# A change to a kernel

A Trainium2 kernel in raw Bass. Each change is traced through the code before it is run; then its result is given, and at the end why.

## The inputs

The reference program's inputs, by name, type and shape:

~~~text
x: float32 [16, 100, 512]
ctx_1024: float32 [16, 722, 512]
mask_BxSxS2_ff0: float32 [16, 100, 722]
g_xattn: float32 [1]
g_ffn: float32 [1]
L0_xattn_Wq: float32 [512, 512]
L0_xattn_bq: float32 [512]
L0_xattn_Wk: float32 [512, 512]
L0_xattn_bk: float32 [512]
L0_xattn_Wv: float32 [512, 512]
L0_xattn_bv: float32 [512]
L0_xattn_Wo: float32 [512, 512]
L0_xattn_bo: float32 [512]
L0_ffn_w1: float32 [8, 512, 1024]
L0_ffn_b1: float32 [8, 1024]
L0_ffn_w2: float32 [8, 1024, 1024]
L0_ffn_b2: float32 [8, 1024]
L0_ffn_w3: float32 [8, 1024, 512]
L0_ffn_b3: float32 [8, 512]
L0_ffn_gate_w: float32 [512, 8]
L0_ffn_gate_b: float32 [8]
~~~

## The kernel

This version passes the check below. Parts that the changes do not touch are left out, as marked.

~~~python
from collections import namedtuple
from contextlib import ExitStack
import numpy as np
import concourse.bass as bass
from concourse import mybir
F32 = mybir.dt.float32
F32R = mybir.dt.float32r
I32 = mybir.dt.int32
U32 = mybir.dt.uint32
ALU = mybir.AluOpType
ACT = mybir.ActivationFunctionType
AX = mybir.AxisListType
P = 128
B, S, D = 16, 100, 512
T = 722
H, HD = 16, 32
# ... lines 17 to 22 left out
TILES = [(0, 121), (121, 121), (242, 120), (362, 120), (482, 120), (602, 120)]
SCALE = float(HD) ** -0.5
EPS = 1e-5
E, HID = 8, 1024
HT = HID // P
BLOCK = 256
# ... lines 29 to 36 left out
ROW = D + 2
# ... lines 38 to 40 left out
TPB = BLOCK // P
BIG = float(np.finfo(np.float32).max)
# ... lines 43 to 49 left out
STEP_EITHER = 10
ROUTE_STEPS = STEP_EITHER + 9
HELD_AFTER = (4, 5)
EARLIER, IN_ALL = 64, 128
Programs = namedtuple("Programs", "gpsimd sync tensor scalar vector routed")
Routed = namedtuple("Routed", "table_step rows_scattered x1_stored spare_filled")
Early = namedtuple("Early", "rows xt h1 h2 w biases b3 weighed_b3 y number weight "
# ... lines 57 to 63 stand in the diff
        def sb(stack, name, shape, dt=F32):
            return stack.enter_context(nc.sbuf_tensor(name, shape, dt))
        def sem(name):
            return top.enter_context(nc.semaphore(name))
# ... lines 68 to 70 left out
        block_expert = sb(top, "block_expert", [1, NSMALL + NBIG], I32)
        block_row = sb(top, "block_row", [1, NSMALL + NBIG], I32)
        shared_from = -(-nc.sbuf_base // 32) * 32
# ... lines 74 to 80 stand in the diff
        block = top.enter_context(nc.Block())
        @block.gpsimd
# ... lines 83 to 110 left out
class Places:
    def __init__(self, nc, start, at=0):
        self.nc, self.start, self.at = nc, start, at
    def go(self, at):
        assert self.at <= at, (self.at, at)
        self.at = at
    def __call__(self, name, shape, dt=F32):
        tensor = self.nc.alloc_sbuf_tensor_at(name, shape, dt, offset=self.start + self.at)
        self.at += -(-int(np.prod(shape[1:])) * 4 // 32) * 32
        return tensor
def early_block(nc, sem, start):
    w = [nc.alloc_sbuf_tensor_at(f"early_w{i + 1}", [P, *W_SHAPES[i]], F32, offset=start + W_AT[2 * i + 1]) for i in range(3)]
    place = Places(nc, start, SMALL_H_END)
    h1 = place("early_h1", [P, HT, BLOCK])
    h2 = place("early_h2", [P, HT, BLOCK])
    xt = place("early_xt", [P, DT, BLOCK])
    assert place.at <= ROWS_AT
    place.go(EARLY_AT)
    rows = place("early_rows", [P, TPB, ROW])
    b3 = place("early_b3", [P, D])
# ... lines 131 to 137 left out
    return Early(rows, xt, h1, h2, w, biases, b3, weighed_b3, y, number, weight,
                 sem("early_rows_loaded"), [[sem(f"early_w{i}_half_{k}_loaded") for k in range(2)] for i in (1, 2, 3)],
# ... lines 140 to 146 left out
    return out[n * S:(n + 1) * S, :] if isinstance(n, int) else out[bass.ds(n * S, S), :]
PROLOGUE = ("K00", "K10", "K20", "K30", "V0", "V1", "K01", "K11", "XT", "K21", "Q", "V2")
# ... lines 149 to 161 stand in the diff
              "K30", "XT", "A2", "Q01", "K11", "K21")
# ... lines 163 to 172 stand in the diff
for body in range(PRO, B + 1):
    _names = {PRO: PROLOGUE, 0: FIRST_BODY, B - 2: LAST_QUERIES, B - 1: LAST_BODY, B: AFTER_LAST
              }.get(body, ODD_BODY if body % 2 else EVEN_BODY)
    for _i, name in enumerate(_names):
        if _i > 0 and (_names[_i - 1], name) in SAME_BANK:
# ... lines 178 to 180 left out
        elif body == PRO and name in ("K20", "K30", "XT", "Q"):
            _bank = 3 if name == "K30" else 2
# ... lines 183 to 189 left out
QUERY_UNITS = [(PRO, "Q")] + [(b, "Q23" if b % 2 else "Q01") for b in range(B - 2)] + [(B - 2, "Q")]
QUERY_TILES = {"Q": range(DT), "Q01": range(0, DT // 2), "Q23": range(DT // 2, DT)}
QUERIES_TO = {u: sum(len(QUERY_TILES[name]) for _, name in QUERY_UNITS[:k]) for k, u in enumerate(QUERY_UNITS)}
def query_unit(b, g):
    if b == 0 or b == B - 1:
        return max(b - 1, PRO), "Q"
    return (b - 2 + b % 2, "Q01") if g < DT // 2 else (b - 1 + b % 2, "Q23")
# ... lines 197 to 199 left out
    units = {0: FIRST_BODY, B - 1: LAST_BODY}.get(body, ODD_BODY if body % 2 else EVEN_BODY)
    return 2 * DT * (body + 1) + [u for u in units if u[0] == "K"].index(f"K{m}{half}")
# ... lines 202 to 208 stand in the diff
    bv_loaded = sem("bv_loaded")
    bq_loaded = sem("bq_loaded")
    small_loaded = sem("small_loaded")
    gates_loaded = sem("gates_loaded")
    raw_loaded = [[sem(f"{w}_loaded_{k}") for k in range(2)] for w in ("wk", "wv")]
# ... lines 214 to 222 left out
    spare_filled = sem("spare_filled")
# ... lines 224 to 238 left out
    xn_ready = sem("xn_ready")
# ... lines 240 to 255 left out
    x2_ready = sem("x2_ready")
    route_step = sem("route_step")
    route_exp = sem("route_exp")
    x2_copied = sem("x2_copied")
    x1_stored = sem("x1_stored")
# ... lines 261 to 266 stand in the diff
    wo_sb = place("wo_sb", [P, DT, D])
    wo_low = nc.alloc_sbuf_tensor_at("wo_low", [P, DT, D], F32R, offset=wo_at)
    o_hl = [place(f"o_{n}", [P, DT, S], F32R) for n in ("high", "low")]
    mask_sb = place("mask_sb", [S, T])
    xn = place("xn", [S, D])
# ... lines 272 to 274 left out
    k_hl = [place(f"k_{n}", [P, DT, T], F32R) for n in ("high", "low")]
# ... lines 276 to 279 left out
    x_ln = place("x_ln", [S, D])
# ... lines 281 to 283 left out
    x2t = place("x2t", [P, DT, S])
# ... lines 285 to 290 left out
    wq_sb = place("wq_sb", [P, DT, D])
    ctx_high_0 = place("ctx_high_0", [P, DT, HALVES[0][1]], F32R)
# ... lines 293 to 298 stand in the diff
    recip = place("recip", [S, HQ])
# ... lines 300 to 305 stand in the diff
    x2 = place("x2", [S, 2, ROW])
    place.go(EARLY_AT)
# ... lines 308 to 310 left out
    xt = place("xt", [P, DT, 2, S])
# ... lines 312 to 318 left out
    gb_sb = place("gb_sb", [S, E])
# ... lines 320 to 328 left out
    before = place("before", [S, S])
# ... lines 330 to 333 left out
    logits = place("logits", [S, E])
    row_max = place("row_max", [S, 1])
    shifted = place("shifted", [S, E])
# ... lines 337 to 343 left out
    row_of = place("row_of", [S, E])
# ... lines 345 to 357 left out
    early_at = place("early_at", [1, 2], I32)
    is_early = place("is_early", [1, E + 1])
# ... lines 360 to 365 stand in the diff
    units_of = table("units_of", [1, E])
    blocks_to = table("blocks_to", [1, 2, E, E])
# ... lines 368 to 379 left out
    def query_places(body, name, m):
        width = S if name == "Q" else 2 * S
        at = (m - QUERY_TILES[name][0]) * width
        parts = [q_t[a][:, m, slot(body + 1), :] if name == "Q" else q_t[a][:, m, :, :].rearrange("p k s -> p (k s)")
                 for a in range(2)]
        return (lambda bank: bank[:, at:at + width]), *parts
    def on_gpsimd(pool):
# ... lines 387 to 415 left out
        made += 1
        pool.wait_ge(route_consts, made)
# ... lines 418 to 428 stand in the diff
            pool.sem_inc(scatter_go, 1)
            for k in range(2):
# ... lines 431 to 437 stand in the diff
        def load_ctx(n, half):
            off, size = HALVES[half]
            src = batch_rows(ctx_in, n).rearrange("(c p) t -> p c t", p=P)
            sp.dma_start(ctx_raw[half][:], src[:, :, off:off + size]).then_inc(ctx_loaded[half], 16)
        def spread(src, rows):
            return src.rearrange("(a n) -> a n", a=1).broadcast_to([rows, src.shape[0]])
        def load_weights(dst, src, loaded, k):
            rows = slice(k * D // 2, (k + 1) * D // 2)
            sp.dma_start(dst[:, 2 * k:2 * k + 2, :],
                         src[rows, :].rearrange("(t p) n -> p t n", p=P)).then_inc(loaded[k], 16)
        def load_first_ctx(k, loaded):
            src = batch_rows(ctx_in, 0).rearrange("(c p) t -> p c t", p=P)
            sp.dma_start(ctx_raw[0][:, 2 * k:2 * k + 2, :], src[:, 2 * k:2 * k + 2, 0:EVEN]).then_inc(loaded, 16)
        load_weights(wo_sb, wk, raw_loaded[0], 0)
        load_first_ctx(0, first_ctx_loaded)
        load_weights(wo_sb, wk, raw_loaded[0], 1)
        load_first_ctx(1, ctx_loaded[0])
        sp.dma_start(bk_sb[:], bk).then_inc(bk_loaded, 16)
        for k in range(2):
            load_weights(wq_sb, wv, raw_loaded[1], k)
        load_ctx(0, 1)
        sp.dma_start(gates_raw[:, 0:1], spread(g_x, P)).then_inc(gates_loaded, 16)
        sp.dma_start(gates_raw[:, 1:2], spread(g_f, P)).then_inc(gates_loaded, 16)
        sp.dma_start(bv_sb[:], spread(bv, TT)).then_inc(bv_loaded, 16)
        sp.dma_start(x_ln[:], x[0]).then_inc(xln_loaded, 16)
        sp.dma_start(bq_sb[:], bq).then_inc(bq_loaded, 16)
# ... lines 464 to 466 left out
        sp.dma_start(wq_sb[:], wq.rearrange("(t p) n -> p t n", p=P)).then_inc(wq_loaded, 16)
        sp.dma_start(mask_sb[:], mask[0]).then_inc(mask_loaded, 16)
        sp.dma_start(wo_sb[:], wo.rearrange("(t p) n -> p t n", p=P)).then_inc(wo_loaded, 16)
# ... lines 470 to 472 left out
        sp.dma_start(gw_sb[:], gw.rearrange("(t p) n -> p t n", p=P)).then_inc(small_loaded, 16)
        sp.dma_start(gb_sb[:], spread(gb, S)).then_inc(small_loaded, 16)
        sp.dma_start(bo_sb[:], spread(bo, S)).then_inc(small_loaded, 16)
        sp.wait_ge(xn_ready, 1)
        sp.dma_start(x_ln[:], x[1]).then_inc(xln_loaded, 16)
        sp.wait_ge(fill_step, 2)
        for t in range(TPB):
            at = slice(t * P, (t + 1) * P)
            sp.dma_start(xs_dram[SPARE_ROW:ROWS, :][at, :], filling[:, 0, :]).then_inc(spare_filled, 16)
            sp.dma_start(out[B * S:, :][at, :], filling[:, 0, 0:D]).then_inc(spare_filled, 16)
        def store(t):
            sp.wait_ge(x1_step, 2 * t + 2)
            sp.dma_start(out_rows(out, t), x_res[:]).then_inc(x1_stored, 16)
            sp.wait_ge(x2_ready, t + 1)
            sp.wait_ge(x1_stored, 16 * t + 16)
        def load_normed(n):
            sp.wait_ge(xn_ready, n)
            sp.dma_start(x_ln[:], batch_rows(x, n)).then_inc(xln_loaded, 16)
# ... lines 491 to 493 left out
        def body(b, t, n, after):
# ... lines 495 to 505 left out
            if n is not None:
                sp.wait_ge(scored, 2 * H * (b + 1))
                sp.dma_start(mask_sb[:], batch_rows(mask, n)).then_inc(mask_loaded, 16)
        def load_early():
# ... lines 510 to 520 left out
            sp.dma_start(early.b3[:], b3[bass.ds(e, 1), :].broadcast_to([P, D])).then_inc(early.b3_loaded, 16)
# ... lines 522 to 540 left out
        sp.wait_ge(spare_filled, 32 * TPB)
    def on_tensor(pe):
# ... lines 543 to 561 left out
        def values(body, i, cs=range(DT)):
# ... lines 563 to 565 left out
            off, rows = TILES[i]
# ... lines 567 to 573 left out
        def transpose_xn(body, n, name="XT"):
            bank, ready = bank_for(body, name)
            pe.wait_ge(xn_ready, n + 1)
            for m in range(DT):
                last = nc.tensor.transpose(bank[:, m * S:(m + 1) * S],
                                           xn[:, m * P:(m + 1) * P], ident[0:S, 0:S])
            last.then_inc(ready, 1)
        def queries(body, name, ms):
            bank, ready = bank_for(body, name, ms[0] == QUERY_TILES[name][0])
            width = S if name == "Q" else 2 * S
            rows = xt[:, :, slot(body + 1), :] if name == "Q" else xt[:].rearrange("p c k s -> p c (k s)")
# ... lines 585 to 593 left out
        def scores(b, g, half):
# ... lines 595 to 600 left out
            for step, (a, c) in enumerate(PRODUCTS):
                for q in range(HQ):
                    rows = slice(q * HD, (q + 1) * HD)
# ... lines 604 to 640 left out
        def transpose_x2(body, t):
            bank, ready = bank_for(body, "X2T")
            pe.wait_ge(x2_ready, t + 1)
            for m in range(DT):
                last = nc.tensor.transpose(bank[:, m * S:(m + 1) * S],
                                           x2[:, 0, m * P:(m + 1) * P], ident[0:S, 0:S])
            last.then_inc(ready, 1)
        def router_logits(body, t):
            bank, ready = bank_for(body, "LG")
            pe.wait_ge(small_loaded, 16 * 3)
            after_unit(body, "X2T")
            for c in range(DT):
                last = nc.tensor.matmul(bank[0:S, 0:E], x2t[:, c, :], gw_sb[:, c, :],
                                        start=(c == 0), stop=(c == DT - 1))
            last.then_inc(ready, 1)
        def count_pairs(body, t):
            bank, ready = bank_for(body, "CNT")
            pe.wait_ge(route_step, ROUTE_STEPS * t + STEP_EITHER)
# ... lines 659 to 753 left out
        def body(b, odd, t, n):
# ... lines 755 to 771 left out
            after_unit(b, "V5")
            attend(b, b, odd, 0)
            transpose_probs(b, 4)
            if odd:
                queries(b, "Q23", (2,))
                transpose_probs(b, 5)
                queries(b, "Q23", (3,))
                transpose_probs(b, 6)
                keys(b, n, 0, 0)
            else:
                keys(b, n, 0, 0)
                transpose_probs(b, 5)
                keys(b, n, 1, 0, FRONT)
# ... lines 785 to 794 stand in the diff
            transpose_probs(b, 8)
            keys(b, n, *((1, 0) if odd else (0, 1)))
            transpose_probs(b, 9)
            m = 0 if odd else 1
            keys(b, n, m, 1, FRONT)
# ... lines 800 to 807 stand in the diff
            scores(b, 3, 1)
            attend(b, b, odd, 2)
# ... lines 810 to 814 left out
            else:
                name = "Q01" if b < B - 2 else "Q"
# ... lines 817 to 928 left out
    def on_scalar(act):
# ... lines 930 to 944 left out
        def rstd_start(which, n):
            act.wait_ge(ln_step[which], LN_STEPS * n + 2)
            nc.scalar.activation(rstd[:, which, 0:1], moments[:, which, 1:2], ACT.Ln,
                                 bias=eps[0:S, 0:1]).then_inc(ln_log[which], 1)
            act.wait_ge(ln_log[which], 2 * n + 1)
            nc.scalar.activation(rstd[:, which, 1:2], rstd[:, which, 0:1], ACT.Exp,
                                 scale=-0.5).then_inc(ln_log[which], 1)
# ... lines 952 to 958 left out
        def copy_transposed(body, name, dst):
            bank, done = take(body, name)
            nc.scalar.activation(dst, bank[:, 0:DT * S].rearrange("p (m s) -> p m s", m=DT),
                                 ACT.Copy).then_inc(done, 1)
# ... lines 963 to 972 left out
        def exps(b, h):
# ... lines 974 to 976 left out
            nc.scalar.activation(p, p, ACT.Exp, bias=neg_max[:, h:h + 1], scale=-1.0,
                                 accum_out=exp_sum[:, h:h + 1]).then_inc(probs_ready, 1)
# ... lines 979 to 982 left out
        def second_copy(t):
            act.wait_ge(x2_ready, t + 1)
            if t > 0:
                act.wait_ge(rows_scattered, 32 * t)
            nc.scalar.activation(x2[:, 1, 0:D], x2[:, 0, 0:D], ACT.Copy).then_inc(x2_copied, 1)
        def route_exps(t):
            act.wait_ge(route_step, ROUTE_STEPS * t + 2)
            nc.scalar.activation(gates[:, 0, :], shifted[:], ACT.Exp,
                                 accum_out=row_sum[:, 0:1]).then_inc(route_exp, 1)
# ... lines 992 to 994 left out
        def first_body():
# ... lines 996 to 1042 left out
            queries_high(b, "Q01")
# ... lines 1044 to 1051 left out
        def body(b, odd, t, n):
            half_used(b - 1, "K30" if b == 1 else "V2")
# ... lines 1054 to 1065 left out
            rstd_start(1, t)
            half_used(b, "V5")
            ctx_high(n, 2)
            ctx_high(n, 3)
            exps(b, 4)
            recip_copy(b, 0)
# ... lines 1072 to 1077 stand in the diff
                queries_high(b, "Q23")
                copy_probs(b, 6)
                keys_high(b, n, 0, 0)
            else:
                keys_high(b, n, 0, 0)
                copy_probs(b, 5)
                exps(b, 7)
# ... lines 1085 to 1109 stand in the diff
            exps(b, 13)
            if not odd:
                queries_high(b, "Q01" if b < B - 2 else "Q")
# ... lines 1113 to 1210 left out
        nc.scalar.activation(bq_sb[:], bq_sb[:], ACT.Copy, scale=SCALE).then_inc(bq_scaled, 1)
# ... lines 1212 to 1218 left out
    def on_vector(dve):
# ... lines 1220 to 1223 left out
        def held():
            dve.sem_inc(waits_carried, 1)
# ... lines 1226 to 1232 left out
        def ln_apply(which, n, src, dst, done):
            r = rstd[:, which, :]
            dve.wait_ge(ln_log[which], 2 * n + 2)
            dve.wait_ge(ln_step[which], LN_STEPS * n + 3)
            nc.vector.scalar_tensor_tensor(r[:, 3:4], r[:, 1:2], r[:, 1:2], r[:, 2:3],
                                           ALU.mult, ALU.mult).then_inc(ln_step[which], 1)
            dve.wait_ge(ln_step[which], LN_STEPS * n + 4)
            scale = (SCALE, 1.0)[which]
            nc.vector.tensor_scalar(r[:, 4:5], r[:, 3:4], -0.5 * scale, 1.5 * scale, ALU.mult, ALU.add
                                    ).then_inc(ln_step[which], 1)
            dve.wait_ge(ln_step[which], LN_STEPS * n + 5)
            nc.vector.tensor_tensor(r[:, 5:6], r[:, 4:5], r[:, 1:2], ALU.mult).then_inc(ln_step[which], 1)
            dve.wait_ge(ln_step[which], LN_STEPS * n + 6)
            nc.vector.tensor_scalar(dst, src, moments[:, which, 0:1], r[:, 5:6],
                                    ALU.subtract, ALU.mult).then_inc(done, 1)
        def norm_in(n):
            dve.wait_ge(xln_loaded, 16 * n + 16)
            ln_stats(0, n, x_ln[:])
        def ctx_low(n, piece):
# ... lines 1252 to 1254 left out
            nc.vector.tensor_tensor(ctx_t[1][half][:, at, :], ctx_raw[half][:, at, :],
                                    ctx_t[0][half][:, at, :].bitcast(F32), ALU.subtract).then_inc(ctx_lo, 1)
        def keys_low(body, n, m, half):
            bank, done = take(body, f"K{m}{half}")
            off, size = HALVES[half]
            dve.wait_ge(k_hi, keys_to(body, m, half))
            nc.vector.scalar_tensor_tensor(k_hl[1][:, m, off:off + size], bank[:, 0:size],
                                           bk_sb[:, m:m + 1], k_hl[0][:, m, off:off + size].bitcast(F32),
                                           ALU.add, ALU.subtract).then_inc(done, 1)
        def values_out(body, odd, i):
            bank, done = take(body, f"V{i}")
            rows = TILES[i][1]
            nc.vector.tensor_tensor(v_sb[odd][0:rows, i, :], bank[0:rows, :], bv_sb[0:rows, :],
                                    ALU.add).then_inc(done, 1)
# ... lines 1269 to 1276 left out
        def score(b, g, half):
# ... lines 1278 to 1281 left out
            for q in range(HQ):
                h = HQ * g + q
                nc.vector.tensor_tensor_reduce(
                    out=probs_of(b, g)[:, q, at], in0=score_bank[q][0:S, 0:size], in1=mask_sb[:, at],
                    scale=-1.0, scalar=BIG, op0=ALU.add, op1=ALU.min,
                    accum_out=half_max[:, half, h:h + 1]).then_inc(scored, 1)
# ... lines 1288 to 1299 left out
        def scale_o(body, b, g):
            bank, done = take(body, f"A{g}")
            dve.wait_ge(r_copied, DT * b + g + 1)
            nc.vector.tensor_tensor(o_t[:, g, :], bank[:, 0:S], r_sb[:], ALU.mult).then_inc(done, 1)
            if g >= DT - 2:
# ... lines 1305 to 1309 left out
                nc.vector.tensor_tensor(o_hl[1][:, gs, :], o_t[:, gs, :], o_hl[0][:, gs, :].bitcast(F32),
                                        ALU.subtract).then_inc(o_split, 1)
        def residual(body, t):
            bank, done = take(body, "Y")
            nc.vector.tensor_tensor(xn[:], bank[0:S, :], bo_sb[:], ALU.add).then_inc(done, 1)
        def residual_add(body, t):
# ... lines 1316 to 1318 left out
            nc.vector.scalar_tensor_tensor(x_res[:], xn[:], gate_x[0:S, 0:1], x_res[:],
                                           ALU.mult, ALU.add).then_inc(x1_step, 2)
            dve.wait_ge(x1_step, 2 * t + 2)
            ln_stats(1, t, x_res[:])
        def norm_out(t):
            if t > 0:
                dve.wait_ge(rows_scattered, 32 * t)
            ln_apply(1, t, x_res[:], x2[:, 0, 0:D], x2_ready)
        def route_then(t, k, ins):
            ins.then_inc(route_step, 1)
# ... lines 1329 to 1342 stand in the diff
            route_then(t, 4, nc.vector.tensor_scalar(gates[:, 1, :], gates[:, 0, :], row_sum[:, 1:2], None, ALU.mult))
            route_then(t, 5, nc.vector.max(top_gate[:], gates[:, 1, :]))
            route_then(t, 6, nc.vector.max_index(top_id[:], top_gate[:], gates[:, 1, :]))
            route_then(t, 7, nc.vector.tensor_copy(top_idf[:], top_id[:, 0:2]))
            for k in range(2):
                route_then(t, 8 + k, nc.vector.tensor_scalar(chosen[:, k, :], expert_id[:], top_idf[:, k:k + 1],
# ... lines 1349 to 1365 stand in the diff
        def aim(t):
            k = STEP_EITHER + 5
            for j in range(2):
                route_then(t, k + 1 + j, nc.vector.tensor_tensor(row_pick[:, j, :], row_of[:], chosen[:, j, :], ALU.mult))
            route_then(t, k + 3, nc.vector.reduce_sum(row_f[:], row_pick[:], AX.X))
            route_then(t, k + 4, nc.vector.tensor_copy(pair_row[:], row_f[:]))
        def pick_early():
# ... lines 1373 to 1379 left out
            def down(ap, n):
                return ap.rearrange("p (a o) -> p a o", o=1).broadcast_to([1, ap.shape[1], n])
            then(nc.vector.tensor_tensor(rows_of[:], next_row[0:1, :], region_row[:], ALU.subtract))
# ... lines 1383 to 1386 left out
            also(nc.vector.tensor_scalar(early_at[:, 1:2], early_id[:], float(REGION), None, ALU.mult))
            then(nc.vector.tensor_scalar(is_early[:, 0:E], expert_id[0:1, :], early_id[:, 0:1], None, ALU.is_equal))
            also(nc.vector.scalar_tensor_tensor(limits[:, :, 0:TPB], down(is_early[:, 0:E], TPB), FAR,
                                                limits[:, :, 0:TPB], ALU.mult, ALU.add))
            also(nc.vector.scalar_tensor_tensor(limits[:, :, MAXB:MAXB + 1], down(is_early[:, 0:E], 1), FAR,
                                                limits[:, :, MAXB:MAXB + 1], ALU.mult, ALU.add))
            also(nc.vector.tensor_scalar(early_first[:], is_early[:, 0:1], float(BLOCK), None, ALU.mult))
            then(nc.vector.tensor_tensor(early_shift[:], is_early[:, 1:E + 1], is_early[:, 0:E], ALU.subtract))
# ... lines 1395 to 1457 left out
        def wo_lower():
            dve.wait_ge(wo_split, 1)
            nc.vector.tensor_tensor(wo_low[:], wo_sb[:], wo_high[:].bitcast(F32), ALU.subtract).then_inc(wo_split, 1)
        def first_body():
# ... lines 1462 to 1488 left out
            norm_in(2)
            keys_low(b, n, 2, 0)
            ln_apply(0, 2, x_ln[:], xn[:], xn_ready)
            recips(b, 2)
            keys_low(b, n, 0, 1)
            score(b, 3, 0)
            keys_low(b, n, 3, 0)
            score(b, 3, 1)
            scale_o(b, b, 2)
            queries_low(b, "Q01")
            wo_lower()
            keys_low(b, n, 1, 1)
            recips(b, 3)
            keys_low(b, n, 2, 1)
        def body(b, odd, t, n):
            dve.wait_ge(mask_loaded, 16 * b + 16)
            score(b, 0, 0)
            keys_low(b, b, 3, 1)
# ... lines 1507 to 1515 left out
            score(b, 1, 0)
            values_out(b, odd, 5)
# ... lines 1518 to 1549 stand in the diff
            place(b, t)
# ... lines 1551 to 1556 stand in the diff
            if not odd:
                queries_low(b, "Q01" if b < B - 2 else "Q")
            values_out(b, 1 - odd, 2)
            if odd:
                keys_low(b, n, 1, 1)
            keys_low(b, n, 2, 1)
            recips(b, 3)
        def last_body(b):
# ... lines 1565 to 1568 left out
            keys_low(b, b, 3, 1)
# ... lines 1570 to 1592 left out
            scale_o(b, b, 2)
            logits_out(b, t)
# ... lines 1595 to 1602 stand in the diff
            scale_o(b + 1, b, 3)
            residual(b + 1, b)
            residual_add(b + 1, b)
            norm_out(b)
# ... lines 1607 to 1614 stand in the diff
            hi, lo = (wk_hl, wv_hl)[w]
            at = slice(2 * k, 2 * k + 2)
            nc.vector.tensor_tensor(lo[:, at, :], (wo_sb, wq_sb)[w][:, at, :], hi[:, at, :].bitcast(F32),
                                    ALU.subtract).then_inc(w_lo, 1)
# ... lines 1619 to 1626 left out
        keys_low(PRO, 0, 0, 0)
        keys_low(PRO, 0, 1, 0)
        ctx_low(0, 2)
        ctx_low(0, 3)
        keys_low(PRO, 0, 2, 0)
        keys_low(PRO, 0, 3, 0)
        norm_in(0)
        dve.wait_ge(bv_loaded, 16)
        values_out(PRO, 0, 0)
        ln_apply(0, 0, x_ln[:], xn[:], xn_ready)
        values_out(PRO, 0, 1)
        for m in range(DT - 1):
            keys_low(PRO, 0, m, 1)
# ... lines 1640 to 1661 left out
def experts(nc, sem, start, banks, ident, block_expert, block_row,
# ... lines 1663 to 1667 left out
    first_loaded = [sem(f"first_w1_half_{k}_loaded") for k in range(2)]
# ... lines 1669 to 1707 left out
    at = [start + a for a in W_AT]
    h_at = at[-1]
    def placed(name, shape, dt, offset):
        return nc.alloc_sbuf_tensor_at(name, shape, dt, offset=offset)
# ... lines 1712 to 1738 left out
        at = i if ahead else len(AHEAD) + i
# ... lines 1740 to 1745 left out
        which, k, of_next = IN_BLOCK[i - STAGES]
# ... lines 1747 to 1752 left out
    def on_sync(sp):
# ... lines 1754 to 1756 left out
        def load_chunk(n, e, i, ahead=False):
# ... lines 1758 to 1764 left out
            rows, _, kt = chunk_source(which, k)
# ... lines 1766 to 1775 left out
        def load_rows(n, e, row):
            if not (isinstance(n, int) and n == 0):
                sp.wait_ge(h1_gelu, HT * (n - 1) + 1)
                sp.sem_inc(small_go, 1)
# ... lines 1780 to 1790 left out
        def load_b3(n, e):
            sp.wait_ge(y_weighed, NSMALL + TPB * n)
            sp.dma_start(b3_sb[:], b3[bass.ds(e, 1), :].broadcast_to([P, D])).then_inc(b3_loaded, 16)
# ... lines 1794 to 1808 left out
        def load_small_rows(j):
# ... lines 1810 to 1813 left out
            sp.dma_start(xs_sb[:, j % 2, :], xs_dram[bass.ds(row, P), :]).then_inc(small_xs_loaded[j % 2], 16)
# ... lines 1815 to 1821 left out
        def load_small_b3(j, e):
            if j > 0:
                sp.wait_ge(b3_weighed, j)
            sp.dma_start(b3_sb[:], b3[bass.ds(e, 1), :].broadcast_to([P, D])).then_inc(b3_loaded, 16)
# ... lines 1826 to 1873 left out
        e, row = expert(0), first_row_of(0)
# ... lines 1875 to 1883 left out
    def on_gpsimd(pool):
        def go():
            pool.sem_inc(pool_go, 1)
# ... lines 1887 to 1898 left out
        def add_rows(n):
            for t in range(TPB):
# ... lines 1901 to 1905 left out
                nc.gpsimd.indirect_dma_start(
                    out=out, out_offset=bass.IndirectOffsetOnAxis(ap=number[:, t:t + 1], axis=0),
                    in_=y_sb[:, t, :], in_offset=None, compute_op=ALU.add).then_inc(rows_added, 16)
# ... lines 1909 to 1915 left out
        def add_small(j):
# ... lines 1917 to 1921 left out
            nc.gpsimd.indirect_dma_start(
                out=out, out_offset=bass.IndirectOffsetOnAxis(ap=number[:, t:t + 1], axis=0),
                in_=y_sb[:, t, :], in_offset=None, compute_op=ALU.add).then_inc(rows_added, 16)
        def early_add(t):
# ... lines 1926 to 1928 left out
            nc.gpsimd.indirect_dma_start(
                out=out, out_offset=bass.IndirectOffsetOnAxis(ap=early.number[:, t:t + 1], axis=0),
                in_=early.y[:, t, :], in_offset=None, compute_op=ALU.add).then_inc(early.rows_added, 16)
        pool.wait_ge(early.rows_loaded, 16)
        nc.gpsimd.tensor_copy(early.number[:], early.rows[:, :, D].bitcast(U32)).then_inc(early.carried, 1)
        nc.gpsimd.tensor_copy(early.weight[:], early.rows[:, :, D + 1]).then_inc(early.carried, 1)
        pool.wait_ge(early.carried, 2)
        pool.wait_ge(routed.x1_stored, 16 * B)
        pool.wait_ge(routed.spare_filled, 32 * TPB)
# ... lines 1938 to 2107 left out
        which, k, _ = (AHEAD if ahead else IN_BLOCK)[i]
# ... lines 2109 to 2204 left out
    def on_vector(dve):
        def chunk_low(n, i, ahead=False):
# ... lines 2207 to 2209 left out
            nc.vector.tensor_tensor(lo, src, hi.bitcast(F32), ALU.subtract).then_inc(chunk_lo[which], 1)
        def rows_low(n):
            for t in range(TPB):
# ... lines 2213 to 2215 left out
                nc.vector.tensor_tensor(xs_t[1][:, :, at], src, xs_t[0][:, :, at].bitcast(F32),
                                        ALU.subtract).then_inc(xs_lo, 1)
        def split_tile(n, layer, m):
# ... lines 2219 to 2223 left out
            nc.vector.tensor_tensor(lo, gelu[:, m % 2, :], hi.bitcast(F32), ALU.subtract).then_inc(lo_done, 1)
# ... lines 2225 to 2230 left out
        def results(n):
            for t in range(TPB):
# ... lines 2233 to 2235 left out
                nc.vector.scalar_tensor_tensor(y_sb[:, t, :], y_bank[t][:], weight[:, t:t + 1], weighed_b3[:, t, :],
                                               ALU.mult, ALU.add).then_inc(y_weighed, 1)
# ... lines 2238 to 2263 left out
        def small_result(j):
# ... lines 2265 to 2269 left out
            nc.vector.scalar_tensor_tensor(y_sb[:, t, :], small_y_bank(j)[:], weight[:, t:t + 1], weighed_b3[:, t, :],
                                           ALU.mult, ALU.add).then_inc(y_weighed, 1)
        def early_b3():
            dve.wait_ge(early.b3_loaded, 16)
            dve.wait_ge(early.second, HT)
            for t in range(TPB):
                nc.vector.tensor_scalar(early.weighed_b3[:, t, :], early.b3[:], early.rows[:, t, D + 1:D + 2], None,
                                        ALU.mult).then_inc(early.b3_weighed, 1)
        def early_result(t):
            dve.wait_ge(early.b3_weighed, TPB)
            dve.wait_ge(early.y_ready, t + 1)
            nc.vector.scalar_tensor_tensor(early.y[:, t, :], y_bank[t][:], early.rows[:, t, D + 1:D + 2],
                                           early.weighed_b3[:, t, :], ALU.mult, ALU.add).then_inc(early.y_weighed, 1)
        def second_low(j, ks):
            for k in ks:
                dve.wait_ge(chunk_hi[1], HT * j + k + 1)
                nc.vector.tensor_tensor(w_hl[1][1][:, k, :], stage[:, k % STAGES, :], w_hl[1][0][:, k, :].bitcast(F32),
                                        ALU.subtract).then_inc(chunk_lo[1], 1)
# ... lines 2288 to 2290 left out
        def split_first(j, m):
# ... lines 2292 to 2294 left out
            nc.vector.tensor_tensor(small_h1[1][:, m, :], gelu[:, m % 2, 0:P], small_h1[0][:, m, :].bitcast(F32),
                                    ALU.subtract).then_inc(small_h1_lo, 1)
# ... lines 2297 to 2331 left out
        with dve.Fori(0, NBIG - 1) as n:
# ... lines 2333 to 2335 left out
_INS = ["x", "ctx_1024", "mask_BxSxS2_ff0", "g_xattn", "g_ffn",
        "L0_xattn_Wq", "L0_xattn_bq", "L0_xattn_Wk", "L0_xattn_bk", "L0_xattn_Wv", "L0_xattn_bv",
        "L0_xattn_Wo", "L0_xattn_bo", "L0_ffn_w1", "L0_ffn_b1", "L0_ffn_w2", "L0_ffn_b2",
        "L0_ffn_w3", "L0_ffn_b3", "L0_ffn_gate_w", "L0_ffn_gate_b"]
# ... lines 2340 to 2342 left out
def kernel(**inputs):
# ... lines 2344 to 2346 left out
    arrays, args = {}, []
    for name in _INS:
        a = np.asarray(inputs[name])
        a = np.ascontiguousarray(a.T if name in _TRANSPOSED else a)
        if name in _COLUMNS_FIRST:
            a = np.ascontiguousarray(np.swapaxes(a, -1, -2))
        if name in _BY_PARTITION:
# ... lines 2354 to 2359 stand in the diff
    return r.results[0]["out_0"][:B * S].reshape(B, S, D)
~~~

## The check

Each version is built for the chip and then run in the instruction-level simulator with its race detector on. The run must end, and the outputs must be finite and agree with the reference within bounds. A version can fail by a data race, a semaphore race, a deadlock, NaN or inf, wrong values, a read of memory that it has not written, or a refusal by the build. The simulator fills memory that was never written with NaN and refuses most reads of bytes that still belong to an earlier tile.

## Change 1, to the kernel above

~~~diff
--- before.py
+++ after.py
@@ -57,7 +57,7 @@
                    "rows_loaded w_loaded bias_loaded b3_loaded transposed copied first raw first_gelu second second_gelu "
                    "y_ready b3_weighed y_weighed carried rows_added")
 def build(nc, x, ctx_in, mask, g_x, g_f, wq, bq, wk, bk, wv, bv, wo, bo,
-          w1, b1, w2, b2, w3, b3, gw, gb, out):
+          w1, b1, w2, b2, w3, b3, gw, gb, gw_rows, out):
     xs_dram = nc.dram_tensor("expert_in_rows", [ROWS, ROW], F32, kind="Internal").ap()
     top = ExitStack()
     with top:
@@ -74,7 +74,7 @@
         sb(top, "shared", [P, (nc.sbuf_top - shared_from) // 4])
         early = early_block(nc, sem, shared_from)
         first = attention(nc, sem, shared_from, bank_rows, banks, ident, block_expert, block_row, early,
-                          xs_dram, x, ctx_in, mask, g_x, g_f, wq, bq, wk, bk, wv, bv, wo, bo, gw, gb, out,
+                          xs_dram, x, ctx_in, mask, g_x, g_f, wq, bq, wk, bk, wv, bv, wo, bo, gw, gb, gw_rows, out,
                           w1, b1, w2, b2, w3, b3)
         then = experts(nc, sem, shared_from, banks, ident, block_expert, block_row,
                        xs_dram, w1, b1, w2, b2, w3, b3, out, first.routed, early)
@@ -149,13 +149,13 @@
 TAIL = ("A3", "Y", "X2T", "LG", "CNT")
 AFTER_LAST = ("Y", "A3", "X2T", "LG", "CNT")
 EVEN_BODY = ("K31", "A3", "V3", "Y", "V4",
-             "V5", "V0", "A0", "K00", "K10", "X2T",
-             "K20", "LG", "A1", "V1", "K01", "K11",
-             "XT", "K30", "CNT", "A2", "Q01", "V2", "K21")
+             "V5", "V0", "A0", "K00", "K10",
+             "XT", "K20", "A1", "V1", "K01", "K11",
+             "K30", "CNT", "A2", "Q01", "V2", "K21")
 ODD_BODY = ("K31", "A3", "V3", "Y", "V4",
-            "V5", "V0", "A0", "Q23", "K00", "X2T",
-            "K20", "LG", "A1", "V1", "K10", "K01",
-            "XT", "K30", "CNT", "A2", "V2", "K11", "K21")
+            "V5", "V0", "A0", "Q23", "K00",
+            "XT", "K20", "A1", "V1", "K10", "K01",
+            "K30", "CNT", "A2", "V2", "K11", "K21")
 FIRST_BODY = ("K31", "V3", "V4", "V5",
               "V0", "A0", "V1", "K00", "XS",
               "K10", "A1", "V2", "K20", "K01",
@@ -163,10 +163,12 @@
 LAST_QUERIES = tuple("Q" if u == "Q01" else u for u in EVEN_BODY if u != "XT")
 LAST_BODY = ("K31", "A3", "V3", "Y", "V4", "V5",
              "A0", "A1", "X2T", "A2", "LG", "CNT")
+IN_ROWS = B - 2
+ROUTER_SLOTS = 4
 LAST_TURNS = LAST_BODY.index("A0")
 PRO = -1
 RUN_UP = 15
-SAME_BANK = {("LG", "A1"), ("CNT", "A2"), ("XT", "A2")}
+SAME_BANK = {("CNT", "A2"), ("XT", "A2")}
 ALL_UNITS = {}
 FILLS = [0, 0, 0, 0]
 _next = 0
@@ -202,7 +204,7 @@
 def slot(b):
     return (b + 1) % 2
 def attention(nc, sem, shared_from, bank_rows, banks, ident, block_expert, block_row, early,
-              xs_dram, x, ctx_in, mask, g_x, g_f, wq, bq, wk, bk, wv, bv, wo, bo, gw, gb, out,
+              xs_dram, x, ctx_in, mask, g_x, g_f, wq, bq, wk, bk, wv, bv, wo, bo, gw, gb, gw_rows, out,
               w1, b1, w2, b2, w3, b3):
     score_bank, pt_bank, unit_bank = banks[0:4], banks[4:6], banks[6:8] + banks[0:2]
     bk_loaded = sem("bk_loaded")
@@ -261,6 +263,10 @@
     scatter_go = sem("scatter_go")
     rows_scattered = sem("rows_scattered")
     table_step = sem("table_step")
+    router_loaded = [sem(f"router_slot_{k}_loaded") for k in range(ROUTER_SLOTS)]
+    router_dot = sem("router_dot")
+    biased_step = sem("biased_step")
+    router_go = sem("router_go")
     early_step = sem("early_step")
     place = Places(nc, shared_from)
     wo_at = shared_from + place.at
@@ -293,6 +299,7 @@
     over_queries = Places(nc, shared_from, W_AT[5])
     more_probs = over_queries("more_probs", [S, HQ, T])
     assert over_queries.at <= place.at
+    dot_rows = place("dot_rows", [S, D])
     place.go(H_AT)
     probs = place("probs", [S, HQ, T])
     recip_sum = place("recip_sum", [S, HQ, HD])
@@ -300,6 +307,7 @@
     place.go(SMALL_H_END)
     v_even = place("v_even", [TT, NT, D])
     ctx_high_1 = place("ctx_high_1", [P, DT, HALVES[1][1]], F32R)
+    filling_at = shared_from + place.at
     filling = place("filling", [P, 1, ROW])
     place.go(ROWS_AT)
     x_res = place("x_res", [S, D])
@@ -360,6 +368,8 @@
     early_shift = place("early_shift", [1, E])
     early_first = place("early_first", [1, 1])
     blocks_of = place("blocks_of", [1, 2, E + 1])
+    router_rows = [place(f"router_rows_{k}", [S, D]) for k in range(ROUTER_SLOTS - 1)]
+    router_rows.append(nc.alloc_sbuf_tensor_at("router_rows_last", [S, D], F32, offset=filling_at))
     assert shared_from + place.at <= nc.sbuf_top, place.at
     table = Places(nc, shared_from, H_AT)
     over = table("over", [1, E, MAXB + MAXPAIRS])
@@ -418,11 +428,20 @@
         nc.gpsimd.affine_select(out=up_to[:], in_=up_to[:], compare_op=ALU.is_ge, fill=0.0,
                                 base=0, pattern=[[1, E], [-1, E]], channel_multiplier=0).then_inc(route_consts, 1)
         assert made + 1 == ROUTE_CONSTS
+        def load_router(e):
+            k = e % ROUTER_SLOTS
+            pool.dma_start(router_rows[k][:], gw_rows[e:e + 1, :].broadcast_to([S, D])
+                           ).then_inc(router_loaded[k], 16)
         for e in range(E):
             pool.wait_ge(scored, 6 * e + 1)
+            if e == E - 1:
+                for k in range(ROUTER_SLOTS - 1):
+                    load_router(k)
             pool.dma_start(xs_dram[e * REGION:(e + 1) * REGION, :].rearrange("(t p) d -> p t d", p=P),
                            filling[:, 0:1, :].broadcast_to([P, REGION // P, ROW])).then_inc(regions_filled, 16)
         pool.wait_ge(regions_filled, 16 * E)
+        pool.wait_ge(spare_filled, 32 * TPB)
+        load_router(ROUTER_SLOTS - 1)
         def scatter(b):
             pool.wait_ge(route_step, ROUTE_STEPS * b + ROUTE_STEPS)
             pool.wait_ge(x2_copied, b + 1)
@@ -431,7 +450,16 @@
                 nc.gpsimd.indirect_dma_start(
                     out=xs_dram, out_offset=bass.IndirectOffsetOnAxis(ap=pair_row[:, k:k + 1], axis=0),
                     in_=x2[:, k, :], in_offset=None).then_inc(rows_scattered, 16)
-        with pool.Fori(0, B) as b:
+        def pass_router(b, upto):
+            for e in range(upto):
+                pool.wait_ge(router_dot, E * b + e + 1)
+                pool.sem_inc(router_go, 1)
+                load_router((e + ROUTER_SLOTS) % E)
+        with pool.Fori(0, IN_ROWS - 1) as b:
+            pass_router(b, E)
+            scatter(b)
+        pass_router(IN_ROWS - 1, E - ROUTER_SLOTS)
+        with pool.Fori(IN_ROWS - 1, B) as b:
             scatter(b)
         pool.wait_ge(rows_scattered, 32 * B)
     def on_sync(sp):
@@ -785,10 +813,10 @@
                 transpose_probs(b, 6)
                 keys(b, n, 1, 0, BACK)
             transpose_probs(b, 7)
-            transpose_x2(b, t)
             scores(b, 2, 0)
+            if b + 2 < B:
+                transpose_xn(b, b + 2)
             keys(b, n, 2, 0)
-            router_logits(b, t)
             scores(b, 2, 1)
             attend(b, b, odd, 1)
             values(b, 1)
@@ -800,8 +828,6 @@
             transpose_probs(b, 10)
             keys(b, n, m, 1, BACK)
             transpose_probs(b, 11)
-            if b + 2 < B:
-                transpose_xn(b, b + 2)
             scores(b, 3, 0)
             keys(b, n, 3, 0)
             count_pairs(b, t)
@@ -1072,6 +1098,8 @@
             exps(b, 5)
             copy_probs(b, 4)
             exps(b, 6)
+            if b + 2 < B:
+                rstd_start(0, b + 2)
             if odd:
                 copy_probs(b, 5)
                 exps(b, 7)
@@ -1085,25 +1113,22 @@
                 copy_probs(b, 6)
                 keys_high(b, n, 1, 0)
             copy_probs(b, 7)
-            copy_transposed(b, "X2T", x2t[:])
+            second_copy(t)
             if b + 2 < B:
-                rstd_start(0, b + 2)
-            second_copy(t)
+                copy_transposed(b, "XT", xt[:, :, slot(b + 2), :])
             keys_high(b, n, 2, 0)
             recip_copy(b, 1)
             exps(b, 8)
             exps(b, 9)
             copy_probs(b, 8)
-            route_exps(t)
             exps(b, 10)
             keys_high(b, n, *((1, 0) if odd else (0, 1)))
             copy_probs(b, 9)
+            route_exps(t)
             exps(b, 11)
             copy_probs(b, 10)
             keys_high(b, n, 0 if odd else 1, 1)
             copy_probs(b, 11)
-            if b + 2 < B:
-                copy_transposed(b, "XT", xt[:, :, slot(b + 2), :])
             keys_high(b, n, 3, 0)
             recip_copy(b, 2)
             exps(b, 12)
@@ -1329,14 +1354,30 @@
             dve.wait_ge(route_step, ROUTE_STEPS * t + k)
             if k in HELD_AFTER:
                 held()
+        def dots(t, es):
+            for e in es:
+                k = e % ROUTER_SLOTS
+                dve.wait_ge(x2_ready, t + 1)
+                if E * t + e > 0:
+                    dve.wait_ge(router_dot, E * t + e)
+                dve.wait_ge(router_loaded[k], 16 * (E // ROUTER_SLOTS * t + e // ROUTER_SLOTS + 1))
+                nc.vector.tensor_tensor_reduce(
+                    out=dot_rows[:], in0=x2[:, 0, 0:D], in1=router_rows[k][:], scale=1.0, scalar=0.0,
+                    op0=ALU.mult, op1=ALU.add, accum_out=logits[:, e:e + 1]).then_inc(router_dot, 1)
+        def biased(t):
+            dve.wait_ge(router_dot, E * (t + 1))
+            nc.vector.tensor_tensor(logits[:], logits[:], gb_sb[:], ALU.add).then_inc(biased_step, 1)
+            dve.wait_ge(biased_step, t + 1)
+        def less_max(t):
+            route_then(t, 1, nc.vector.reduce_max(row_max[:], logits[:], AX.X))
+            route_then(t, 2, nc.vector.tensor_scalar(shifted[:], logits[:], row_max[:, 0:1], None, ALU.subtract))
         def logits_out(body, t):
             bank, done = take(body, "LG")
             nc.vector.tensor_tensor(logits[:], bank[0:S, 0:E], gb_sb[:], ALU.add).then_inc(done, 1)
         def logits_less_max(body, t):
             bank, fills = unit(body, "LG")
             dve.wait_ge(emptied[bank], fills)
-            route_then(t, 1, nc.vector.reduce_max(row_max[:], logits[:], AX.X))
-            route_then(t, 2, nc.vector.tensor_scalar(shifted[:], logits[:], row_max[:, 0:1], None, ALU.subtract))
+            less_max(t)
         def choose(t):
             dve.wait_ge(route_exp, t + 1)
             route_then(t, 3, nc.vector.reciprocal(row_sum[:, 1:2], row_sum[:, 0:1]))
@@ -1349,17 +1390,16 @@
                                                              None, ALU.is_equal))
             route_then(t, STEP_EITHER, nc.vector.tensor_tensor(either[:], chosen[:, 0, :], chosen[:, 1, :], ALU.add))
         def carry(t):
-            k = STEP_EITHER
+            k = STEP_EITHER + 1
             route_then(t, k + 1, nc.vector.tensor_scalar(x2[:, :, D + 1], top_gate[:, 0:2], gate_f[0:S, 0:1],
                                                          None, ALU.mult))
             for j in range(2):
                 route_then(t, k + 2 + j, nc.vector.tensor_copy(x2[:, j, D:D + 1].bitcast(U32), token[:]))
             route_then(t, k + 4, nc.vector.tensor_scalar(token[:], token[:], float(S), None, ALU.add))
         def place(body, t):
-            k = STEP_EITHER
             bank, done = take(body, "CNT")
             _, fills = unit(body, "CNT")
-            route_then(t, k + 5, nc.vector.tensor_tensor(row_of[:], bank[0:S, EARLIER:EARLIER + E],
+            route_then(t, STEP_EITHER + 1, nc.vector.tensor_tensor(row_of[:], bank[0:S, EARLIER:EARLIER + E],
                                                          next_row[0:S, :], ALU.add))
             nc.vector.tensor_tensor(next_row[:], bank[:, IN_ALL:IN_ALL + E], next_row[:], ALU.add).then_inc(done, 1)
             dve.wait_ge(done, fills)
@@ -1518,32 +1558,34 @@
             norm_out(t)
             score(b, 1, 1)
             values_out(b, 1 - odd, 0)
+            if b + 2 < B:
+                norm_in(b + 2)
             scale_o(b, b, 0)
             ctx_low(n, 2)
             ctx_low(n, 3)
+            if b + 2 < B:
+                ln_apply(0, b + 2, x_ln[:], xn[:], xn_ready)
             if odd:
                 queries_low(b, "Q23")
-                if b + 2 < B:
-                    norm_in(b + 2)
+                dots(t, (0, 1))
                 keys_low(b, n, 0, 0)
             else:
                 keys_low(b, n, 0, 0)
-                if b + 2 < B:
-                    norm_in(b + 2)
+                dots(t, (0, 1))
                 keys_low(b, n, 1, 0)
             recips(b, 1)
             score(b, 2, 0)
-            logits_out(b, t)
+            dots(t, (2,))
             keys_low(b, n, 2, 0)
             score(b, 2, 1)
             scale_o(b, b, 1)
-            logits_less_max(b, t)
+            dots(t, (3, 4))
             values_out(b, 1 - odd, 1)
-            if b + 2 < B:
-                ln_apply(0, b + 2, x_ln[:], xn[:], xn_ready)
+            dots(t, (5, 6, 7))
+            biased(t)
+            less_max(t)
+            keys_low(b, n, *((1, 0) if odd else (0, 1)))
             choose(t)
-            keys_low(b, n, *((1, 0) if odd else (0, 1)))
-            carry(t)
             keys_low(b, n, 0 if odd else 1, 1)
             recips(b, 2)
             score(b, 3, 0)
@@ -1551,6 +1593,7 @@
             keys_low(b, n, 3, 0)
             score(b, 3, 1)
             scale_o(b, b, 2)
+            carry(t)
             aim(t)
             if t == FIRST_BATCHES - 1:
                 pick_early()
@@ -1595,8 +1638,8 @@
             logits_less_max(b, t)
             choose(t)
             early_raw(2)
+            place(b, t)
             carry(t)
-            place(b, t)
             aim(t)
             recips(b, 3)
             early_raw(3)
@@ -1607,8 +1650,8 @@
             logits_out(b + 1, b)
             logits_less_max(b + 1, b)
             choose(b)
+            place(b + 1, b)
             carry(b)
-            place(b + 1, b)
             aim(b)
         def weights_low(w, k):
             dve.wait_ge(w_hi, 2 * w + k + 1)
@@ -2354,6 +2397,9 @@
             a = np.ascontiguousarray(np.swapaxes(a.reshape(*a.shape[:-1], -1, P), -1, -2))
         arrays[f"in_{name}"] = a
         args.append(nc.dram_tensor(f"in_{name}", a.shape, mybir.dt.from_np(a.dtype), kind="ExternalInput").ap())
+    rows = np.ascontiguousarray(np.asarray(inputs["L0_ffn_gate_w"]).T)
+    arrays["in_gate_rows"] = rows
+    args.append(nc.dram_tensor("in_gate_rows", rows.shape, mybir.dt.from_np(rows.dtype), kind="ExternalInput").ap())
     args.append(nc.dram_tensor("out_0", (B * S + BLOCK, D), F32, kind="ExternalOutput").ap())
     build(nc, *args)
     r = run_bass_kernel_spmd(nc, [arrays], core_ids=[0])
~~~

### Trace

1. Diff in order.
 - `build` and `attention` gain `gw_rows`.
 - The unit tables drop X2T and LG from the even and odd bodies and move XT before K20. `SAME_BANK` loses (LG, A1).
 - New semaphores are `router_loaded[4]`, `router_dot`, `biased_step` and `router_go`.
 - New buffers are `dot_rows`, three `router_rows` at the tail, and a fourth over `filling`.
 - Pool loads router rows and its scatter loop is split.
 - PE drops `transpose_x2` and `router_logits` from the body and moves `transpose_xn`.
 - Scalar moves `rstd_start`, the XT copy and `route_exps`.
 - Vector gains `dots`, `biased` and `less_max`, and reorders `place` and `carry`.
 - The host adds `in_gate_rows`.

2. Does PE's order match the tables? Even PE gives K00, K10, scores(2,0), XT, K20, A1, V1, K01, K11, K30, CNT, A2, Q01, V2, K21, which equals EVEN_BODY. Odd gives Q23, K00, XT, K20, A1, V1, K10, K01, K30, CNT, A2, V2, K11, K21, which is equal too. The order of K units is unchanged, so `keys_to` indices stand. The last body keeps X2T, A2, LG, CNT with no LG, A1 neighbours. Body 14 drops XT, and `b + 2 < B` is false there on all three engines.

3. Bank turns, assuming two alternating banks x and y. Even: K00 x, K10 y, XT x, K20 y, A1 x, V1 y, K01 x, K11 y, K30 x, CNT y, A2 y. XT needs K00 emptied, and `keys_low(b, n, 0, 0)` comes before score(2,0). K20 needs K10 emptied, also earlier. A1 needs XT emptied by Scalar right after `second_copy`. K01 needs `scale_o` 1, which precedes `dots(t, (3, 4))`. K11 needs `values_out` 1. A2 needs CNT emptied by `place`, whose input PE produces before scores(3,1). Odd XT needs Q23 emptied, and `queries_low` is ahead of the dots. No cycle appears in these.

4. Can the early LayerNorm hang? Vector stops in `ln_apply(0, b + 2)` for `ln_log[0]`. Scalar reaches `rstd_start` after copy_probs 4 and exps 6. Transposing probs 4 follows A0, whose bank needs only V5 or V0 emptied, both earlier on Vector. exps 6 needs score(1,1), also earlier. `norm_in(b + 2)` needs x[b+2], loaded once `xn_ready` reaches b+2, which body b-1 supplies. Where `load_normed` sits in sync's body is left out.

5. Is `xt` overwritten while Q23 reads it? In odd body b, Q23 reads batches b and b+1, and XT for b+2 lands in the slot of b. Q23's matmuls precede the XT transposes on PE, and the Trainium skill's tensor-engine page says matmuls complete in program order. Scalar's copy waits on the XT fill. Even body 2 overwrites batch 2, last read by Q23 in body 1, and Q01 then reads batches 3 and 4. `xn` is next overwritten by `residual` of the next body, behind the Y fill, which is later than XT.

6. Router slot counts. Dot (t,e) waits 16*(2t + e//4 + 1) on slot e%4. Initial loads give 16. After dot (0,0) Pool loads row 4 into slot 0, giving 32, as (0,4) demands. After dot (0,4) row 0 is reloaded, giving 48, as (1,0) demands. Middle t=6, e=5 wants 16*14; slot 1 has had 1 + 2*6 + 1 = 14 loads. Last t=13, e=7 wants 16*28; slot 3 has 1 + 2*13 + 1 = 28. `pass_router(IN_ROWS - 1, 4)` leaves no surplus load. Each reload follows `router_dot` of the last reader, and one DMA is in flight per slot, so a count of 16 cannot mix two DMAs.

7. Does Pool start in time? Row e=7 waits `scored` 43. Body 0 gives 32, and body 1's score(1,0) passes 43, before `norm_out` and the dots. In later trips Pool runs pass_router(t) then scatter(t), whose route step 19 comes after the dots of t. scatter(t) is needed only by `norm_out(t + 1)`. The second loop covers 13, 14 and 15, so all 16 scatters occur.

8. Slot 3 lies over `filling`: 2048 bytes inside 2056. Readers of `filling` are the eight region DMAs and four spare DMAs. `pool.wait_ge(regions_filled, 16 * E)` and `pool.wait_ge(spare_filled, 32 * TPB)` (64 = 4*16) stand before the load. `early_xt` may share these bytes. The writing lines of early data are left out.

9. `dot_rows` follows the place cursor, which is at or beyond the end of `more_probs`, and `place.go(H_AT)` asserts the fit. Early w3 may cover it. `more_probs` occupies the front of the same area, and its users run later than dots(13), but the load's waits are left out.

10. The dot itself: `tensor_tensor_reduce` with mult, add, scale 1 and initial 0 gives the sum of x2 times row, the same instruction `score` uses, with a [S,1] accumulator. Both inputs start at partition 0. Each dot waits for the previous `router_dot`, ordering the writes of `dot_rows` and the reuse of `logits`. The Trainium skill's Vector page warns that a same-engine read after write needs a semaphore; `biased` waits `E * (t + 1)`, and `less_max` follows a `biased_step` wait.

11. Removing `router_logits` removes PE's `small_loaded` wait before `gb_sb` is read. Is `gb_sb` still covered? The same semaphore also counts `bo_sb`, read by `residual` in body 1 ahead of the dots, and previously ahead of the removed wait as well. A sound guard for `bo_sb` on this semaphore needs the full 48, which includes `gb_sb`. That guard is not printed, but `residual` is untouched and precedes `biased`.

12. Route steps: choose ends at 10, place is 11, carry 12 to 15, aim 16 to 19. All three callers (body, last body, after last) use place, carry, aim. CNT waits only on step 10. `choose` waits for `route_exps`, now after copy_probs 9. That needs transpose 9, behind K01 (odd: K10), which needs A1 emptied, and step 2 is issued by Vector before it. Closed. `carry` writes columns D and D+1 of x2, while `second_copy` writes 0 to D-1; the scatter waits on both.

13. Layout: `gate_w.T` is [E, D] if the raw weight is [D, E]. `_TRANSPOSED` is left out. Three tail rows add 6144 bytes under an assert, and the total cannot be formed; nor can the semaphore total, which rises by seven.

14. Weighing: no printed line yields a race or a cycle. The riskiest new access is the slot 3 load over `filling`, closed by the `regions_filled` and `spare_filled` waits. What remains is hidden: sync order, space, and early buffers over new rows. The forecast is a pass.

Verdict before the run: it passes the check (chance of passing: 79 in 100).

### Result

The version passed the check. It also gave the right result on a Trainium2 chip.

## Why change 1 passed

A near version failed with a data race:

~~~text
RaceCondition: Single-core race (core 0)
WRITE(dot_rows_89) without proper synchronization with prior op WRITE(dot_rows_89) which is DVE instruction #214, but this WRITE is only synchronized with DVE instructions through #210.
Prior Instruction I-16469 : DVE TENSOR_TENSOR_REDUCE wait:S[router_slot_0_loaded]>=16 out=[dt.float32@dot_rows_89_set:[[512, 100], [1, 512]], dt.float32@logits_121_set:[[8, 100], [1, 1]]] in=[dt.float32@x2_97_set:[[1028, 100], [1, 512]], dt.float32@router_rows_0_150_set:[[512, 100], [1, 512]], 0, 1] isa_opcode=174 verify=True op_name=TENSOR_TENSOR_REDUCE rd1_en=True subdim=0 shape=CustomDveShape.TTSS imm2=0.0 row=2 perf_max=0 stateful=False 
[cut]
~~~

From that version to this one:

~~~diff
--- before.py
+++ after.py
@@ -267,4 +267,5 @@
     router_dot = sem("router_dot")
     biased_step = sem("biased_step")
+    router_go = sem("router_go")
     early_step = sem("early_step")
     place = Places(nc, shared_from)
@@ -453,4 +454,5 @@
             for e in range(upto):
                 pool.wait_ge(router_dot, E * b + e + 1)
+                pool.sem_inc(router_go, 1)
                 load_router((e + ROUTER_SLOTS) % E)
         with pool.Fori(0, IN_ROWS - 1) as b:
@@ -1357,4 +1359,6 @@
                 k = e % ROUTER_SLOTS
                 dve.wait_ge(x2_ready, t + 1)
+                if E * t + e > 0:
+                    dve.wait_ge(router_dot, E * t + e)
                 dve.wait_ge(router_loaded[k], 16 * (E // ROUTER_SLOTS * t + e // ROUTER_SLOTS + 1))
                 nc.vector.tensor_tensor_reduce(
~~~

All eight dots of a batch write the same scratch, `out=dot_rows[:]`, on Vector. The line that keeps those writes apart is `dve.wait_ge(router_dot, E * t + e)`. Each dot increments `router_dot` by one, so dot (0,1) waits for 1, (0,2) for 2, and (1,0) for 8. Only the very first dot has no predecessor.

The near version lacks that wait. Its message reports two unordered writes of `dot_rows_89`. The prior write waits `router_slot_0_loaded` >= 16, and 16 * (2t + e//4 + 1) on slot 0 is 16 only for t = 0, e = 0. The later write is cut off; it is likely dot (0,1). Its other waits are `x2_ready` and `router_loaded[1]` >= 16. That first load of slot 1 is issued before Pool's first `router_dot` wait, so neither orders it behind dot (0,0). From e = 4 the reload orders a dot only behind the dot four earlier.

The deciding rule comes from the message: two Vector writes of the same bytes need a wait or an explicit drain between them, even in program order. The Trainium skill's Vector page measures only the read-after-write case. The added `router_go` increments have no printed waiter, and the reported pair does not involve them. Whether the near version harms a chip: not run.

The trace in hindsight. The forecast was right. Step 10 decided it: it names the `router_dot` wait as ordering the writes of `dot_rows`, the pair the near version's message reports. Step 14 ranked the slot 3 load as riskier, which was a choice and no false count.

Step 7 is false in "needed only by `norm_out(t + 1)`": `second_copy` also has `act.wait_ge(rows_scattered, 32 * t)`, and Pool ends on `32 * B`.

Step 10 also credits the `router_dot` wait with too much in "the reuse of `logits`". At `E * t` that count shows only that the dots of the previous batch are done, not that `biased` and `less_max` have finished with `logits`. The waits on `biased_step` and on `route_step` inside `route_then` order that reuse.

Step 3 guessed two alternating banks. Steps 4, 8, 9, 11, 12 and 13 leaned on left-out lines: sync's order, early buffer writers, `more_probs` users, the `small_loaded` guard, PE's waits in `keys`, and the space and semaphore totals. The pass settles these doubts for the check, and the right result was also seen on the chip.

To carry over. When a change adds a run of Vector instructions that share one throwaway output, check that a wait or an explicit drain orders each behind the previous one's completion; a wait on an input load orders them only if that load was itself held until the previous instruction was complete.
